# Two-stream cross-attention with a quantised and a GELU feed-forward layer

A Trainium2 kernel in raw Bass, and a series of changes to it. Each change is traced through the code, then its result is given.

One block per engine runs a two-stage pipeline in which `steps` gives layer 0 batch `i` and layer 1 batch `i - 1`: two peeled trips, a `Fori` loop from 2 to `B`, and a closing trip. Later `steps_b` runs the second feed-forward over groups of `GB` batches. Data sits in slices of one SBUF arena handed out by `take`, and matmuls go through eight PSUM banks, with fp32 operands split into fp16 high and low parts. Order comes from semaphores: `filled` and `read` for each bank, `Signal` counts for each batch, and a `Chain` that makes an engine wait for its own previous instruction. Pool fills its constants at the start with thirteen instructions, each counted on `const_ready`.

## The inputs

The reference program's inputs, by name, type and shape:

~~~text
x: float32 [16, 256, 512]
ctx_768: float32 [16, 256, 384]
L0_xattn_Wq: float32 [512, 512]
L0_xattn_bq: float32 [512]
L0_xattn_Wk: float32 [384, 512]
L0_xattn_bk: float32 [512]
L0_xattn_Wv: float32 [384, 512]
L0_xattn_bv: float32 [512]
L0_xattn_Wo: float32 [512, 512]
L0_xattn_bo: float32 [512]
L0_xattn_ln_gamma: float32 [512]
L0_xattn_ln_beta: float32 [512]
L0_ffn_weight: float32 [512, 512]
L1_xattn_Wq: float32 [512, 512]
L1_xattn_bq: float32 [512]
L1_xattn_Wk: float32 [384, 512]
L1_xattn_bk: float32 [512]
L1_xattn_Wv: float32 [384, 512]
L1_xattn_bv: float32 [512]
L1_xattn_Wo: float32 [512, 512]
L1_xattn_bo: float32 [512]
L1_ffn_W1: float32 [2048, 512]
L1_ffn_b1: float32 [2048]
L1_ffn_W2: float32 [512, 2048]
L1_ffn_b2: float32 [512]
~~~

## The kernel

This version passes the check below. Parts that the changes do not touch are left out, as marked.

~~~python
from contextlib import ExitStack
import numpy as np
import concourse.bass as bass
from concourse import mybir
P = 128
F32 = mybir.dt.float32
F16 = mybir.dt.float16
I32 = mybir.dt.int32
ACT = mybir.ActivationFunctionType
ALU = mybir.AluOpType
AX_X = mybir.AxisListType.X
B, S, D, CD = 16, 256, 512, 384
H, HD = 16, 32
FF = 2048
NT = S // P
DC, CC, FC = D // P, CD // P, FF // P
EPS = 1e-5
SCALE = HD ** -0.5
CLAMP = 1e4
MAGIC = 1.5 * 2.0 ** 23
WS = 64.0
QS = 32.0
HAD = float(np.float32(1.0 / np.sqrt(D)))
QW = 3 * HD
VP = 66
OW = 33
HG = 4
GB = 2
BT = GB * NT
PREP = 8
class Signal:
    def __init__(self, sem, per_batch):
        self.sem, self.per_batch = sem, per_batch
    def at(self, b, k=None):
        return b * self.per_batch + (self.per_batch if k is None else k)
class Chain:
    def __init__(self, eng, sem):
        self.eng, self.sem, self.n, self.offset = eng, sem, 0, 0
    def __call__(self, ins):
        ins.then_inc(self.sem, 1)
        self.n += 1
        self.eng.wait_ge(self.sem, self.offset + self.n)
# ... lines 43 to 69 left out
POOLS = {"T": (0, 1, 4), "J": (2, 3, 7, 5, 6), "S0": (4, 1), "S1": (5, 6), "O": (2, 3, 7, 0)}
class Use:
    def __init__(self, bank, filled_at, free_at, read_at):
        self.bank, self.filled_at, self.free_at, self.read_at = bank, filled_at, free_at, read_at
# ... lines 74 to 88 left out
_COUNTS = {k: plan(k, [[0] * 8] * 2, None)[1] for k in ((0,), (0, 1))}
def plus(base, counts, times=1):
    return [[a + times * n for a, n in zip(x, y)] for x, y in zip(base, counts)]
def steps(eng, emit, chain=None):
    both = _COUNTS[(0, 1)]
    base = [[0] * 8] * 2
    emit((0,), 0, plan((0,), base, None)[0])
    base = plus(base, _COUNTS[(0,)])
    before = chain.n if chain else 0
    emit((0, 1), 1, plan((0, 1), base, None)[0])
    base = plus(base, both)
    per = chain.n - before if chain else 0
    with eng.Fori(2, B) as i:
        if chain:
            chain.offset = (i - 2) * per
        since = {n: (i - 2) * n for n in sorted({n for x in both for n in x})}
        emit((0, 1), i, plan((0, 1), base, [[since[n] for n in x] for x in both])[0])
    if chain:
        chain.offset = 0
        chain.n += per * (B - 3)
    base = plus(base, both, B - 2)
    emit((1,), B, plan((1,), base, None)[0])
def xattn_ffn(nc, t):
    with ExitStack() as ctx:
        def sem(name):
            return ctx.enter_context(nc.semaphore(name))
        def dram(name, shape, dt=F32):
            return nc.dram_tensor(name, shape, dt, kind="Internal").ap()
        psum = ctx.enter_context(nc.psum_tensor("psum", [P, 8, 512], F32))
        words = 49152
        arena = ctx.enter_context(nc.sbuf_tensor("arena", [P, words], F32))
        top = [0]
        def take(n):
            top[0] += n
            assert top[0] <= words, top[0]
            return arena[:, top[0] - n:top[0]]
        def bank(n):
            return psum[:, n, :]
# ... lines 127 to 141 left out
        def tiles(ap, n=NT):
            return ap.rearrange("p (t n) -> p t n", t=n)
        X = [tiles(take(NT * D)) for _ in range(2)]
# ... lines 145 to 149 left out
        qf0 = tiles(take(NT * D))
        kv0 = take(4 * D)
        qk_raw = [take(2 * NT * H * QW // 2) for _ in range(2)]
        qks = [a.bitcast(F16).rearrange("p (j t h s d) -> p j t h s d", j=2, t=NT, h=H, s=3) for a in qk_raw]
        def qk_hi_of(l, j, k):
            return qks[l][:, j, k, :, 0:3:2 - j, :] if j == 0 else qks[l][:, j, k, :, 0:2, :]
        def qk_one_hi_of(l, j, k):
            return qks[l][:, j, k, :, 0, :]
        def qk_lo_of(l, j, k):
            return qks[l][:, j, k, :, 1 + j, :]
        vs = [take(NT * H * VP // 2).bitcast(F16).rearrange("p (t h d) -> p t h d", t=NT, h=H) for _ in range(2)]
        qkT_raw = [take(2 * H * S // 2) for _ in range(2)]
        qkT = [a.bitcast(F16).rearrange("p (j h n) -> p j h n", j=2, h=H) for a in qkT_raw]
        kv1 = qkT_raw[1][:, H * S - 3 * D:H * S]
        end_a = top[0]
        kf0 = [kv0[:, 0:D], kv0[:, D:2 * D]]
        vf0 = [kv0[:, 2 * D:3 * D], kv0[:, 3 * D:4 * D]]
        CT = tiles(kv0[:, 2 * D:2 * D + NT * CD])
        tq = kf0
        yf = vf0
        pf = [vf0, [xT_raw[1][:, 0:D], xT_raw[1][:, D:2 * D]]]
        xp = qf0
        NP = 3
        ph = [qk_raw[l][:, 0:NP * D // 2].bitcast(F16).rearrange("p (r n) -> p r n", r=NP) for l in range(2)]
        pl = [qk_raw[l][:, NP * D // 2:NP * D].bitcast(F16).rearrange("p (r n) -> p r n", r=NP) for l in range(2)]
        nq = tiles(qk_raw[0][:, 0:NT * D // 2].bitcast(F16))
        nT = qk_raw[0][:, NT * D // 2:NT * D].bitcast(F16).rearrange("p (c n) -> p c n", c=DC)
        sm = [0]
        def tiny(n):
            sm[0] += n
            return small[:, sm[0] - n:sm[0]]
# ... lines 181 to 214 left out
        NG = 4
# ... lines 216 to 222 left out
        def batch(d, b):
            return d[b] if isinstance(b, int) else d[bass.ds(b, 1)].rearrange("a p t d -> p (a t) d")
        filled = [sem(f"bank{n}_filled") for n in range(8)]
        read = [sem(f"bank{n}_read") for n in range(8)]
        CONSTS = 13
# ... lines 228 to 237 left out
        def signals(name, *per_batch):
            return [Signal(sem(f"{name}_{l}"), k) for l, k in enumerate(per_batch)]
# ... lines 240 to 287 left out
        def later(eng, s, value):
            if not isinstance(value, int) or value > 0:
                eng.wait_ge(s, value)
        def g_lo_wait(eng, s, f):
            later(eng, g_lo[f % 2], s * (FC // 2) + f // 2 + 1)
# ... lines 293 to 309 left out
        def all_read(eng, uses):
            for u in {u.bank: u for u in uses}.values():
                eng.wait_ge(read[u.bank], u.read_at)
        def heads(ap):
            return ap.rearrange("p (h d) -> p h d", h=H)
        block = ctx.enter_context(nc.Block())
        W = [(l, m) for l in range(2) for m in "qkvo"]
# ... lines 317 to 368 left out
            def load(s, slot):
                for g in range(GB):
                    sp.dma_start(Xb[slot][:, g * NT:(g + 1) * NT, :], batch(x2d, s * GB + g)).then_inc(xb_loaded[slot], 16)
            def store(s, slot):
                sp.wait_ge(yb_ready, s * BT + BT)
                for g in range(GB):
                    sp.dma_start(batch(od, s * GB + g), Xb[slot][:, g * NT:(g + 1) * NT, :]).then_inc(yb_stored, 16)
# ... lines 376 to 387 left out
        def _(pool):
            chain = Chain(pool, pool_step)
            gp = nc.gpsimd
            gp.memset(ident, 0.0).then_inc(const_ready, 1)
            gp.memset(identh, 0.0).then_inc(const_ready, 1)
            pool.wait_ge(const_ready, 2)
            for m in (ident, identh):
                gp.affine_select(out=m, in_=m, compare_op=ALU.not_equal, fill=1.0, base=0,
                                 pattern=[[-1, P]], channel_multiplier=1).then_inc(const_ready, 1)
            for ap, value in ((half4, -0.5), (eps4, EPS), (qs4, QS), (had4, HAD)):
                gp.memset(ap, value).then_inc(const_ready, 1)
            gp.memset(one4, -1.0).then_inc(const_ready, 1)
            gp.memset(magic, MAGIC).then_inc(const_ready, 1)
            gp.memset(one_col, 1.0).then_inc(const_ready, 1)
            for l in range(2):
                gp.memset(vs[l][:, :, :, HD:HD + 2], 1.0).then_inc(const_ready, 1)
            pool.wait_ge(const_ready, CONSTS)
            pool.wait_ge(consts_loaded, 16 * (len(row_names) + 1))
            def rstd(name, ts):
                at = slice(ts[0], ts[0] + len(ts))
                chain(gp.tensor_tensor(tmp[name][:, at], mv[name][:, at, 1], eps4[:, at], ALU.add))
                return gp.tensor_tensor(rs[name][:, at], tmp[name][:, at], half4[:, at], ALU.pow)
            def step(streams, i, use):
                bs = {0: i, 1: i - 1}
                for l in streams:
# ... lines 413 to 416 left out
                    bias = rows["L0_xattn_ln_beta" if l == 0 else "L1_xattn_bo"]
                    gp.tensor_tensor(X[l], X[l], bias.unsqueeze(1).to_broadcast([P, NT, D]), ALU.add).then_inc(xbias[l].sem, 1)
                for l in streams:
                    b = bs[l]
                    vf = vf0 if l == 0 else [kv1[:, 2 * D:3 * D]] * 2
                    if l == 0:
                        pool.wait_ge(guarded.sem, guarded.at(b))
                        chain(gp.tensor_tensor(tmp["N"], ssq, half4, ALU.pow))
                        gp.tensor_tensor(rn, tmp["N"], qs4, ALU.mult).then_inc(norms.sem, 1)
                    for k in range(NT):
                        pool.wait_ge(v_hi[l].sem, v_hi[l].at(b, k + 1))
                        gp.tensor_tensor(vs[l][:, k, :, HD + 2:VP], heads(vf[k]), vs[l][:, k, :, 0:HD],
                                         ALU.subtract).then_inc(v_lo[l].sem, 1)
                    if l == 0:
                        pool.wait_ge(qk_hi[0].sem, qk_hi[0].at(b))
                        pool.wait_ge(qk_lo[0].sem, qk_lo[0].at(b))
                        gp.tensor_tensor(qf0, qf0, rows["L0_xattn_bo"].unsqueeze(1).to_broadcast([P, NT, D]),
                                         ALU.add).then_inc(qf_biased.sem, 1)
                for n in range(H + 1):
                    for l, h in ((1, n - 1), (0, n)):
                        if l in streams and 0 <= h < H and not lo_on_dve[l][h]:
                            b = bs[l]
                            pool.wait_ge(p_hi[l].sem, p_hi[l].at(b, h + 1))
                            if h >= NP:
                                pool.wait_ge(av_done[l].sem, av_done[l].at(b, h + 1 - NP))
                            gp.tensor_tensor(pl[l][:, h % NP, :], pf[l][h % 2], ph[l][:, h % NP, :],
                                             ALU.subtract).then_inc(p_lo_pool[l].sem, 1)
                if 0 in streams:
                    b = i
                    for k in range(NT):
                        pool.wait_ge(stats_E.sem, stats_E.at(b, k + 1))
                        rstd("E", [k]).then_inc(rstd_E.sem, 1)
                    for k in range(NT):
                        pool.wait_ge(stats_F.sem, stats_F.at(b, k + 1))
                        rstd("F", [k]).then_inc(rstd_F.sem, 1)
                    for k in range(NT):
                        pool.wait_ge(absmax.sem, absmax.at(b, k + 1))
                        chain(gp.tensor_tensor(tmp["Q"][:, k:k + 1], qsc[:, k:k + 1], one4[:, 0:1], ALU.pow))
                        gp.tensor_tensor(qrs[:, k:k + 1], tmp["Q"][:, k:k + 1], had4[:, 0:1], ALU.mult).then_inc(qscale.sem, 1)
                    for k in range(NT):
                        u = use["f0", k]
                        pool.wait_ge(read[u.bank], u.read_at)
                        gp.tensor_tensor(tq[k], tq[k], xp[:, k, :], ALU.add).then_inc(x1_ready.sem, 1)
            steps(pool, step, chain)
            def prep_b(s, slot):
                pool.wait_ge(statsB, s * BT + BT)
                chain(gp.tensor_tensor(tmp["B"], mv["B"][:, :, 1], eps4, ALU.add))
                gp.tensor_tensor(rs["B"], tmp["B"], half4, ALU.pow).then_inc(rstdB, 1)
                pool.wait_ge(xnb_ready, s * BT + BT)
                gp.tensor_tensor(Xb[slot], Xb[slot], b2_row.unsqueeze(1).to_broadcast([P, BT, D]), ALU.add).then_inc(xb_biased, 1)
            def step_b(s, slot, r, has_next):
                for f in range(FC):
                    if f % 2 == 0:
                        pool.wait_ge(g_hi, s * FC + f + 1)
                        gp.tensor_tensor(gl[:, f % NG, :], gf[f % 2], gh[:, f % NG, :], ALU.subtract).then_inc(g_lo[0], 1)
                    if f == PREP and has_next:
                        prep_b(s + 1, 1 - slot)
            prep_b(0, 0)
            steps_b(step_b, pool, chain)
        @block.scalar
        def _(act):
            sc = nc.scalar
            act.wait_ge(const_ready, CONSTS)
            for n, (l, m) in enumerate(W):
                c = wsplit[l, m].shape[2]
                act.wait_ge(w_loaded[n % 2], 16 * (n // 2 + 1))
                sc.activation(wsplit[l, m][:, 0], stage_w[n % 2][:, 0:c, :], ACT.Copy, scale=WS).then_inc(w_hi, 1)
            for c in range(DC):
                act.wait_ge(setup_pe, c + 2)
                sc.activation(tern0[:, c, :], bank(c + 1).bitcast(F16)[:, 0:D], ACT.Copy).then_inc(setup_act, 1)
            act.wait_ge(setup_pe, 1)
            sc.activation(wsc_row, bank(0), ACT.Copy).then_inc(setup_act, 1)
            act.wait_ge(setup_act, DC + 1)
            def twice(ap):
                return heads(ap).unsqueeze(2).to_broadcast([P, H, 2, HD])
            def hi(src_use, dst, sig, extra=()):
                act.wait_ge(filled[src_use.bank], src_use.filled_at)
                n = dst.shape[1]
                sc.activation(dst, bank(src_use.bank)[:, 0:n * P].rearrange("p (c n) -> p c n", c=n), ACT.Copy).then_inc(sig, 1)
            def step(streams, i, use):
                bs = {0: i, 1: i - 1}
                for l in streams:
                    for k in range(NT):
                        hi(use["x", l, k], xT[l][:, 0, :, k * P:(k + 1) * P], xT_hi[l].sem)
                    if l == 0:
                        if not (isinstance(i, int) and i == 0):
                            act.wait_ge(ctxT_copied.sem, ctxT_copied.at(i - 1))
                        for k in range(NT):
                            hi(use["c", k], cT[0][:, 0, :, k * P:(k + 1) * P], ctxT_hi.sem)
                for l in streams:
                    b = bs[l]
                    if l == 0:
                        for k in range(NT):
                            for j, src in enumerate((qf0[:, k, :], kf0[k])):
                                u = use["qkv", 0, k, j]
                                act.wait_ge(read[u.bank], u.read_at)
                                if j + 2 * k:
                                    act.wait_ge(squares.sem, squares.at(b, 2 * k + j))
                                sc.activation(xn[0][:, 0, :], src, ACT.Square, accum_out=ssq[:, 2 * k + j:2 * k + j + 1]).then_inc(squares.sem, 1)
                        act.wait_ge(norms.sem, norms.at(b))
                    for k in range(NT):
                        for j in range(2):
                            if l == 0:
                                src = (qf0[:, k, :], kf0[k])[j]
                                sc.activation(qk_hi_of(0, j, k), twice(src), ACT.Copy, scale=rn[:, 2 * k + j:2 * k + j + 1]).then_inc(qk_hi[0].sem, 1)
                            else:
                                u = use["qkv", 1, k, j]
                                act.wait_ge(read[u.bank], u.read_at)
                                sc.activation(qk_hi_of(1, j, k), twice(kv1[:, j * D:(j + 1) * D]), ACT.Copy).then_inc(qk_hi[1].sem, 1)
                for l in streams:
                    if l == 1:
                        act.wait_ge(qk_lo[1].sem, qk_lo[1].at(bs[1]))
                        act.wait_ge(v_lo[1].sem, v_lo[1].at(bs[1]))
                    for k in range(NT):
                        for j in range(2):
                            for g in range(2):
                                u = use["st", l, k, j, g]
                                act.wait_ge(filled[u.bank], u.filled_at)
                                sc.activation(qkT[l][0:QW, j, g * 8:(g + 1) * 8, k * P:(k + 1) * P],
                                              bank(u.bank).bitcast(F16)[0:QW].rearrange("p (h n) -> p h n", h=8),
                                              ACT.Copy).then_inc(read[u.bank], 1)
                for n in range(H + 1):
                    for l, h in ((1, n - 1), (0, n)):
# ... lines 540 to 543 left out
                        if l == 0:
                            act.wait_ge(filled[u.bank], u.filled_at)
                            if h == 0:
                                act.wait_ge(v_lo[0].sem, v_lo[0].at(b))
                        else:
                            act.wait_ge(shifted.sem, shifted.at(b, h + 1))
                        if h >= 2:
                            lo_wait(act, l, b, h - 2)
                        sc.activation(pf[l][h % 2], bank(u.bank), ACT.Exp,
                                      scale=SCALE / (QS * QS) if l == 0 else SCALE).then_inc(read[u.bank], 1)
# ... lines 554 to 556 left out
                if 0 in streams:
# ... lines 558 to 560 left out
                    for k in range(NT):
                        act.wait_ge(qscale.sem, qscale.at(b, k + 1))
                        u = use["had", k]
                        sc.activation(tq[k], bank(u.bank), ACT.Identity, bias=magic, scale=qrs[:, k:k + 1]).then_inc(read[u.bank], 1)
                    for k in range(NT):
                        u = use["nt", k]
                        act.wait_ge(filled[u.bank], u.filled_at)
                        sc.activation(nT[:, :, k * P:(k + 1) * P],
                                      bank(u.bank).bitcast(F16)[:, 0:D].rearrange("p (c n) -> p c n", c=DC),
                                      ACT.Copy).then_inc(read[u.bank], 1)
                    act.wait_ge(x1_ready.sem, x1_ready.at(b))
                    act.dma_start(batch(x1d, b), kv0[:, 0:2 * D].rearrange("p (t n) -> p t n", t=NT)).then_inc(x1_stored.sem, 16)
            def lo_wait(eng, l, b, h):
                if lo_on_dve[l][h]:
                    eng.wait_ge(p_lo_dve[l].sem, p_lo_dve[l].at(b, sum(lo_on_dve[l][:h + 1])))
                else:
                    eng.wait_ge(p_lo_pool[l].sem, p_lo_pool[l].at(b, h + 1 - sum(lo_on_dve[l][:h + 1])))
            steps(act, step)
            for w, dst in ((0, w1T), (1, w2T)):
                for g in range(DC * FC // 8):
                    act.wait_ge(wtr_filled, w * 8 + g + 1)
                    src = bank(g % 4).bitcast(F16)
                    if w == 0:
                        out = dst[:, g % DC, (g // DC) * 8 * P:(g // DC + 1) * 8 * P]
                        sc.activation(out, src, ACT.Copy).then_inc(wtr_read, 1)
                    else:
                        out = dst[:, (g // 4) * 8:(g // 4 + 1) * 8, (g % 4) * P:(g % 4 + 1) * P]
                        sc.activation(out, src.rearrange("p (c n) -> p c n", c=8), ACT.Copy).then_inc(wtr_read, 1)
            act.wait_ge(wb_loaded, 64)
            def prep_b(s):
                for k in range(BT):
                    act.wait_ge(xTb_filled, s * BT + k + 1)
                    sc.activation(xTb[:, 0, :, k * P:(k + 1) * P], bank(6 + k % 2).rearrange("p (c n) -> p c n", c=DC),
                                  ACT.Copy).then_inc(xTb_hi, 1)
            def step_b(s, slot, r, has_next):
                for f in range(FC):
                    act.wait_ge(h_filled, s * FC + f + 1)
                    g_lo_wait(act, s, f - 2)
                    sc.activation(gf[f % 2], bank(4 + f % 2), ACT.Gelu, bias=b1c[:, f:f + 1]).then_inc(gelu_done, 1)
                if has_next:
                    prep_b(s + 1)
            prep_b(0)
            steps_b(step_b, act)
        @block.vector
        def _(dve):
            chain = Chain(dve, dve_step)
            v = nc.vector
            dve.wait_ge(const_ready, CONSTS)
            dve.wait_ge(consts_loaded, 16 * (len(row_names) + 1))
            for n, (l, m) in enumerate(W):
                c = wsplit[l, m].shape[2]
                dve.wait_ge(w_hi, n + 1)
                v.scalar_tensor_tensor(out=wsplit[l, m][:, 1], in0=stage_w[n % 2][:, 0:c, :], scalar=WS,
                                       in1=wsplit[l, m][:, 0], op0=ALU.mult, op1=ALU.subtract).then_inc(w_split, 1)
            dve.wait_ge(w_loaded[0], 16 * (len(W) // 2 + 1))
            chain(v.tensor_reduce(wthr[:, 0:DC], stage_w[0], AX_X, ALU.add, apply_absolute_value=True))
            chain(v.tensor_scalar(wsum_rows, wthr[:, 0:DC], 1.0 / D, 1e-5, ALU.mult, ALU.max))
            v.tensor_scalar(wthr[:, 0:DC], wsum_rows, 0.5, None, ALU.mult).then_inc(setup_dve, 1)
            v.tensor_scalar(wthr[:, DC:2 * DC], wsum_rows, -0.5, None, ALU.mult).then_inc(setup_dve, 1)
            dve.wait_ge(setup_dve, 2)
            for c in range(DC):
                v.tensor_scalar(gt0[:, c, :], stage_w[0][:, c, :], wthr[:, DC + c:DC + c + 1], None, ALU.is_lt).then_inc(dve_step, 1)
                chain.n += 1
            dve.wait_ge(dve_step, chain.n)
            for c in range(DC):
                ins = v.scalar_tensor_tensor(out=tr0[:, c, :], in0=stage_w[0][:, c, :], scalar=wthr[:, c:c + 1],
                                             in1=gt0[:, c, :], op0=ALU.is_gt, op1=ALU.subtract)
                if c < DC - 1:
                    chain(ins)
            ins.then_inc(setup_dve, 1)
            dve.wait_ge(setup_act, DC + 1)
            def ln_stats(name, src, k, sig):
                v.bn_stats(st[:, 6 * k:6 * k + 6], src)
                dve.drain()
                v.bn_aggr(mv[name][:, k, :], st[:, 6 * k:6 * k + 6]).then_inc(sig, 1)
            def normalise(name, dst, src, k, sig):
                v.tensor_scalar(dst, src, mv[name][:, k, 0:1], rs[name][:, k:k + 1], ALU.subtract, ALU.mult).then_inc(sig, 1)
            def lo(u, dst, upper, hi_sig, value):
                dve.wait_ge(hi_sig, value)
                n = dst.shape[1]
                v.tensor_tensor(dst, bank(u.bank)[:, 0:n * P].rearrange("p (c n) -> p c n", c=n), upper,
                                ALU.subtract).then_inc(read[u.bank], 1)
            def step(streams, i, use):
                bs = {0: i, 1: i - 1}
                first = isinstance(i, int) and i == 0
                def cols(a, s, k):
                    return a[:, s, :, k * P:(k + 1) * P]
                for l in streams:
                    b = bs[l]
# ... lines 650 to 665 left out
                for l in streams:
# ... lines 667 to 669 left out
                    for k in range(NT):
                        for j, m in enumerate("qkv"):
# ... lines 672 to 678 left out
                                        dve.wait_ge(qk_lo[1].sem, qk_lo[1].at(b, 2 * (k - 1) + j + 1))
                                    else:
                                        dve.wait_ge(v_lo[1].sem, v_lo[1].at(b, k))
                            dve.wait_ge(filled[u.bank], u.filled_at)
                            v.scalar_tensor_tensor(out=dst, in0=bank(u.bank), scalar=1.0 / WS, in1=rows[f"L{l}_xattn_b{m}"],
                                                   op0=ALU.mult, op1=ALU.add).then_inc(read[u.bank], 1)
                            if j == 2:
                                dve.wait_ge(read[u.bank], u.read_at)
                                v.tensor_copy(vs[l][:, k, :, 0:HD], heads(dst)).then_inc(v_hi[l].sem, 1)
                        if l == 1:
                            for j in range(2):
                                dve.wait_ge(qk_hi[1].sem, qk_hi[1].at(b, 2 * k + j + 1))
                                v.tensor_tensor(qk_lo_of(1, j, k), heads(kv1[:, j * D:(j + 1) * D]),
                                                qk_one_hi_of(1, j, k), ALU.subtract).then_inc(qk_lo[1].sem, 1)
                    if l == 0:
                        dve.wait_ge(squares.sem, squares.at(b))
                        v.tensor_scalar(ssq, ssq, 1e-24, None, ALU.max).then_inc(guarded.sem, 1)
                        for k in range(NT):
                            for j in range(2):
                                dve.wait_ge(qk_hi[0].sem, qk_hi[0].at(b, 2 * k + j + 1))
                                src = (qf0[:, k, :], kf0[k])[j]
                                v.scalar_tensor_tensor(out=qk_lo_of(0, j, k), in0=heads(src),
                                                       scalar=rn[:, 2 * k + j:2 * k + j + 1], in1=qk_one_hi_of(0, j, k),
                                                       op0=ALU.mult, op1=ALU.subtract).then_inc(qk_lo[0].sem, 1)
                if 1 in streams:
                    for h in range(H):
                        u = use["mx", h]
                        dve.wait_ge(filled[u.bank], u.filled_at)
                        v.tensor_reduce(mx[:, :, h], bank(u.bank).rearrange("p (t n) -> p t n", t=NT), AX_X,
                                        ALU.max).then_inc(read[u.bank], 1)
                    dve.wait_ge(read[u.bank], u.read_at)
                    chain(v.tensor_scalar(mx, mx, CLAMP / SCALE, -CLAMP / SCALE, ALU.min, ALU.max))
                    v.tensor_scalar(mneg, mx, -1.0, None, ALU.mult).then_inc(shift_ready.sem, 1)
                for n in range(H + 4):
                    if 1 in streams and n < H:
                        u = use["s", 1, n]
                        dve.wait_ge(filled[u.bank], u.filled_at)
                        v.tensor_scalar(bank(u.bank), bank(u.bank), CLAMP / SCALE, -CLAMP / SCALE, ALU.min,
                                        ALU.max).then_inc(clipped.sem, 1)
                    for l, h in ((1, n - 1), (0, n)):
                        if l not in streams or not 0 <= h < H:
# ... lines 720 to 738 left out
                for l in streams:
                    b = bs[l]
                    dve.wait_ge(xbias[l].sem, xbias[l].at(b))
                    for k in range(NT):
                        u = use["y", l, k]
                        if l == 1:
                            dve.wait_ge(filled[u.bank], u.filled_at)
                            v.scalar_tensor_tensor(out=X[1][:, k, :], in0=bank(u.bank), scalar=1.0 / WS, in1=X[1][:, k, :],
                                                   op0=ALU.mult, op1=ALU.add).then_inc(read[u.bank], 1)
                            continue
                        if k == 0:
                            dve.wait_ge(qf_biased.sem, qf_biased.at(b))
                        dve.wait_ge(filled[u.bank], u.filled_at)
                        v.scalar_tensor_tensor(out=yf[k], in0=bank(u.bank), scalar=1.0 / WS, in1=qf0[:, k, :],
                                               op0=ALU.mult, op1=ALU.add).then_inc(read[u.bank], 1)
                        dve.wait_ge(read[u.bank], u.read_at)
                        ln_stats("E", yf[k], k, stats_E.sem)
                    if l == 0:
                        for k in range(NT):
# ... lines 758 to 760 left out
                            v.scalar_tensor_tensor(out=xp[:, k, :], in0=yf[k], scalar=rs["E"][:, k:k + 1], in1=X[0][:, k, :],
                                                   op0=ALU.mult, op1=ALU.add).then_inc(xp_ready.sem, 1)
                            dve.wait_ge(xp_ready.sem, xp_ready.at(b, k + 1))
                            ln_stats("F", xp[:, k, :], k, stats_F.sem)
                if 0 in streams:
# ... lines 766 to 771 left out
                    for k in range(NT):
# ... lines 773 to 775 left out
                        chain(v.tensor_scalar(am[:, k:k + 1], am[:, k:k + 1], HAD, 1e-5, ALU.mult, ALU.max))
                        v.tensor_scalar(qsc[:, k:k + 1], am[:, k:k + 1], 1.0 / 7.0, None, ALU.mult).then_inc(absmax.sem, 1)
                    for k in range(NT):
                        u = use["had", k]
                        dve.wait_ge(read[u.bank], u.read_at)
                        v.tensor_scalar(nq[:, k, :], tq[k], MAGIC, 7.0, ALU.subtract, ALU.min).then_inc(nq_ready.sem, 1)
                    for k in range(NT):
                        u = use["f0", k]
                        dve.wait_ge(filled[u.bank], u.filled_at)
                        v.scalar_tensor_tensor(out=tq[k], in0=bank(u.bank), scalar=qsc[:, k:k + 1], in1=wsc_row,
                                               op0=ALU.mult, op1=ALU.mult).then_inc(read[u.bank], 1)
            def attn_out(l, b, g, u):
                dve.wait_ge(av_done[l].sem, av_done[l].at(b, (g + 1) * HG))
                o = bank(u.bank)[:, 0:NT * HG * OW].rearrange("p (t h d) -> p t h d", t=NT, h=HG)
                chain(v.reciprocal(rden[l], o[:, :, :, HD]))
                dst = xn[l].rearrange("p t (h d) -> p t h d", h=H)[:, :, g * HG:(g + 1) * HG, :]
                for k in range(NT):
                    ins = v.tensor_tensor(dst[:, k], o[:, k, :, 0:HD], rden[l][:, k, :].unsqueeze(2).to_broadcast([P, HG, HD]), ALU.mult)
                    if k == NT - 1:
                        ins.then_inc(read[u.bank], 1)
            steps(dve, step, chain)
            for w in range(2):
# ... lines 798 to 800 left out
                chain(v.tensor_reduce(wab, wst.rearrange("p (c n) -> p c n", c=FC), AX_X, ALU.add, apply_absolute_value=True))
                v.tensor_reduce(wsum[:, w:w + 1], wab, AX_X, ALU.add).then_inc(wb_part, 1)
                dve.wait_ge(wb_sum, w + 1)
                chain(v.tensor_scalar(wthr[:, 0:1], bank(5)[:, 0:1], 1.0 / (D * FF), 1e-8, ALU.mult, ALU.max))
# ... lines 805 to 810 left out
            def prep_b(s, slot, r):
                dve.wait_ge(xb_loaded[slot], r * (16 * GB) + 16 * GB)
                for k in range(BT):
                    ln_stats("B", Xb[slot][:, k, :], k, statsB)
                dve.wait_ge(rstdB, s + 1)
                dve.wait_ge(statsB, s * BT + BT)
                for k in range(BT):
                    normalise("B", xnb[:, k, :], Xb[slot][:, k, :], k, xnb_ready)
            def split_b(s):
                for k in range(BT):
                    dve.wait_ge(xTb_hi, s * BT + k + 1)
                    v.tensor_tensor(xTb[:, 1, :, k * P:(k + 1) * P], bank(6 + k % 2).rearrange("p (c n) -> p c n", c=DC),
                                    xTb[:, 0, :, k * P:(k + 1) * P], ALU.subtract).then_inc(xTb_read, 1)
            def step_b(s, slot, r, has_next):
# ... lines 825 to 830 left out
                        v.tensor_tensor(gl[:, f % NG, :], gf[f % 2], gh[:, f % NG, :], ALU.subtract).then_inc(g_lo[1], 1)
                    if f == PREP and has_next:
                        prep_b(s + 1, 1 - slot, r + slot)
                if has_next:
                    split_b(s + 1)
                dve.wait_ge(xb_biased, s + 1)
                dve.wait_ge(g_used, s * FC + FC)
                for k in range(BT):
                    v.tensor_tensor(Xb[slot][:, k, :], bank(k), Xb[slot][:, k, :], ALU.add).then_inc(yb_ready, 1)
            prep_b(0, 0, 0)
            split_b(0)
            steps_b(step_b, dve, chain)
        @block.tensor
        def _(pe):
            te = nc.tensor
            pe.wait_ge(const_ready, CONSTS)
            pe.wait_ge(setup_dve, 3)
            for c in range(DC):
                mm = te.matmul(bank(0)[:, c * P:(c + 1) * P], wsum_rows[:, c:c + 1].to_broadcast([P, P]), ident,
                               start=True, stop=True)
            mm.then_inc(setup_pe, 1)
            for c in range(DC):
                for o in range(DC):
                    mm = te.transpose(bank(c + 1).bitcast(F16)[:, o * P:(o + 1) * P], tr0[:, o, c * P:(c + 1) * P], identh)
                mm.then_inc(setup_pe, 1)
            pe.wait_ge(w_split, len(W))
            pe.wait_ge(setup_act, DC + 1)
            def open_bank(u):
                if not (isinstance(u.free_at, int) and u.free_at == 0):
                    pe.wait_ge(read[u.bank], u.free_at)
            def product(out, lhs, w, k, chunks):
                for c in range(chunks):
                    x_hi, x_lo = (lhs[:, s, c, k * P:(k + 1) * P] for s in range(2))
                    te.matmul(out, x_hi, w[:, 0, c, :], start=(c == 0), stop=False)
                    te.matmul(out, x_hi, w[:, 1, c, :], start=False, stop=False)
                    mm = te.matmul(out, x_lo, w[:, 0, c, :], start=False, stop=(c == chunks - 1))
                return mm
            def turn(u, src, chunks):
                open_bank(u)
                for c in range(chunks):
                    mm = te.transpose(bank(u.bank)[:, c * P:(c + 1) * P], src[:, c * P:(c + 1) * P], ident)
                mm.then_inc(filled[u.bank], 1)
            def step(streams, i, use):
# ... lines 874 to 883 left out
                for l in streams:
# ... lines 885 to 887 left out
                    for k in range(NT):
# ... lines 889 to 893 left out
                        for j, m in enumerate("qkv"):
                            u = use["qkv", l, k, j]
                            open_bank(u)
                            src, n = (xT[l], DC) if m == "q" else (cT[l], CC)
                            product(bank(u.bank), src, wsplit[l, m], k, n).then_inc(filled[u.bank], 1)
                for l in streams:
                    b = bs[l]
# ... lines 901 to 923 left out
                for n in range(H + 3):
# ... lines 925 to 927 left out
                            pe.wait_ge(shift_ready.sem, shift_ready.at(bs[1]))
                        pe.wait_ge(clipped.sem, clipped.at(bs[1], h + 1))
                        u = use["s", 1, h]
                        out = bank(u.bank).rearrange("p (k t n) -> p k t n", k=NT, t=NT)
                        for k in range(NT):
                            mm = te.matmul(out[:, :, k, :], mneg[:, k, h:h + 1].to_broadcast([P, P]),
                                           identh.unsqueeze(1).to_broadcast([P, NT, P]), start=False, stop=True,
                                           skip_group_check=True)
                        mm.then_inc(shifted.sem, 1)
                    for l in (0, 1):
                        if l in streams and n < H:
                            u = use["s", l, n]
                            open_bank(u)
                            for k in range(NT):
                                mm = te.matmul(bank(u.bank)[:, k * S:(k + 1) * S], qkT[l][0:QW, 1, n, k * P:(k + 1) * P],
                                               qkT[l][0:QW, 0, n, :], start=(k == 0), stop=True,
                                               skip_group_check=True)
                            mm.then_inc(filled[u.bank], 1)
                    for l in (0, 1):
                        h = n - 2 - l
                        if l in streams and 0 <= h < H:
                            attend(l, bs[l], h, use["o", l, h // HG])
                for l in streams:
                    all_read(pe, [use["o", l, g] for g in range(H // HG)])
                    for k in range(NT):
                        turn(use["ot", l, k], xn[l][:, k, :], DC)
                for l in streams:
                    for k in range(NT):
                        u = use["ot", l, k]
                        pe.wait_ge(read[u.bank], u.read_at)
                        u = use["y", l, k]
                        open_bank(u)
# ... lines 960 to 1034 left out
            def turn_b(s):
                for k in range(BT):
                    pe.wait_ge(xnb_ready, s * BT + k + 1)
                    later(pe, xTb_read, s * BT + k - 1)
                    for c in range(DC):
                        mm = te.transpose(bank(6 + k % 2)[:, c * P:(c + 1) * P], xnb[:, k, c * P:(c + 1) * P], ident)
                    mm.then_inc(xTb_filled, 1)
            def up(s, f):
                later(pe, gelu_done, s * FC + f - 1)
                for c in range(DC):
                    for part in range(2):
                        mm = te.matmul(bank(4 + f % 2), w1T[:, c, f * P:(f + 1) * P], xTb[:, part, c, :],
                                       start=(c + part == 0), stop=(c + part == DC))
                mm.then_inc(h_filled, 1)
            def down(s, f):
                if f == 0:
                    later(pe, yb_ready, s * BT)
                g_lo_wait(pe, s, f)
                for k in range(BT):
                    for n, src in enumerate((gh, gl)):
                        mm = te.matmul(bank(k), src[:, f % NG, k * P:(k + 1) * P], w2T[:, f, :],
                                       start=(f + n == 0), stop=(f + n == FC))
                mm.then_inc(g_used, 1)
            def step_b(s, slot, r, has_next):
                pe.wait_ge(xTb_read, s * BT + BT)
                up(s, 0)
                up(s, 1)
                for f in range(FC):
                    if f == FC - 2 and has_next:
                        turn_b(s + 1)
                    down(s, f)
                    if f + 2 < FC:
                        up(s, f + 2)
            turn_b(0)
            steps_b(step_b, pe)
_ROWS = ["L0_xattn_bq", "L0_xattn_bk", "L0_xattn_bv", "L0_xattn_bo", "L0_xattn_ln_gamma", "L0_xattn_ln_beta",
         "L1_xattn_bq", "L1_xattn_bk", "L1_xattn_bv", "L1_xattn_bo"]
_INS = ["x", "ctx_768", "L0_xattn_Wq", "L0_xattn_Wk", "L0_xattn_Wv", "L0_xattn_Wo", "L0_ffn_weight",
        "L1_xattn_Wq", "L1_xattn_Wk", "L1_xattn_Wv", "L1_xattn_Wo", "L1_ffn_W1", "L1_ffn_b1", "L1_ffn_W2",
        "L1_ffn_b2"] + _ROWS
def hadamard_signs():
    h = np.array([[1.0]])
    while h.shape[0] < P:
        h = np.block([[h, h], [h, -h]])
    return np.concatenate([h, -h, -h, h], axis=1).astype(np.float16)
def kernel(**inputs):
# ... lines 1081 to 1087 left out
    for name, a in arrays.items():
        t[name[3:]] = nc.dram_tensor(name, a.shape, mybir.dt.from_np(a.dtype), kind="ExternalInput").ap()
    t["out"] = nc.dram_tensor("out_0", (B, S, D), F32, kind="ExternalOutput").ap()
# ... lines 1091 to 1094 left out
~~~

## The check

Each version is built for the chip and then run in the instruction-level simulator with its race detector on. The run must end, and the outputs must be finite and agree with the reference within bounds. A version can fail by a data race (a PSUM bank conflict among them), a semaphore race, a deadlock, NaN or inf, wrong values, a read of memory that it has not written, or a refusal by the build. The simulator fills memory that was never written with NaN and refuses most reads of bytes that still belong to an earlier tile.

## Change 1, to the kernel above

~~~diff
--- before.py
+++ after.py
@@ -451,8 +451,10 @@
                         rstd("F", [k]).then_inc(rstd_F.sem, 1)
                     for k in range(NT):
                         pool.wait_ge(absmax.sem, absmax.at(b, k + 1))
-                        chain(gp.tensor_tensor(tmp["Q"][:, k:k + 1], qsc[:, k:k + 1], one4[:, 0:1], ALU.pow))
-                        gp.tensor_tensor(qrs[:, k:k + 1], tmp["Q"][:, k:k + 1], had4[:, 0:1], ALU.mult).then_inc(qscale.sem, 1)
+                        chain(gp.tensor_scalar(tmp["Q"][:, k:k + 1], am[:, k:k + 1], HAD, 1e-5, ALU.mult, ALU.max))
+                        chain(gp.tensor_scalar(qsc[:, k:k + 1], tmp["Q"][:, k:k + 1], 1.0 / 7.0, None, ALU.mult))
+                        chain(gp.tensor_tensor(tmp["Q"][:, k + 2:k + 3], qsc[:, k:k + 1], one4[:, 0:1], ALU.pow))
+                        gp.tensor_scalar(qrs[:, k:k + 1], tmp["Q"][:, k + 2:k + 3], HAD, None, ALU.mult).then_inc(qscale.sem, 1)
                     for k in range(NT):
                         u = use["f0", k]
                         pool.wait_ge(read[u.bank], u.read_at)
~~~

On Pool, the change derives `qsc` and `qrs` from `am` in four steps, the first three chained, using `tmp["Q"]` columns `k` and `k + 2`, in place of the two steps that start from the `qsc` written by the Vector block. Two things are to be checked: whether `am` after `absmax` holds the value that a scaling by `HAD` expects, and whether `tmp["Q"]` has a column `k + 2` for every `k`.

Before it signals `absmax`, the Vector block runs `v.tensor_scalar(am[:, k:k + 1], am[:, k:k + 1], HAD, 1e-5, ALU.mult, ALU.max)`, which writes back over `am`, and then sets `qsc` to `am / 7`. Pool waits on `absmax`, so the `am` it reads is already scaled, and its new first step scales by `HAD` again. `HAD` is 1/sqrt(512), or 0.0442. Wherever the 1e-5 floor does not bind, the new `qsc` is 0.0442 of the right one and `qrs` is 22.6 times too large.

In `tmp["Q"]`, `k` is 0 or 1, so the steps use columns 0 and 2, then 1 and 3, each ordered by `chain`. Its width is not printed, and the finding does not rest on it.

The two errors would cancel, but a limit lies between them: `nq` is `tq - MAGIC` capped at 7.0. An entry whose scaled size equals `am` should map to 7; it now maps to 158 and is cut to 7. Vector then multiplies the `f0` bank by the shrunken `qsc`. Large positive entries lose most of their size and negative ones do not, so the layer's output is wrong.

Verdict: it gives wrong values.

Result: the version gave wrong values.

~~~text
output 0 (16, 256, 512): relative error 1.654e-01 (under 2e-2 is asked for); farthest at (7, 59, 449): 443.121826171875 for 931.9354248046875
~~~

## Change 2, to the kernel above

This one passes the check and is taken as given; a later change starts from it.

~~~diff
--- before.py
+++ after.py
@@ -605,7 +605,7 @@
         def _(dve):
             chain = Chain(dve, dve_step)
             v = nc.vector
-            dve.wait_ge(const_ready, CONSTS)
+            dve.wait_ge(const_ready, 10)
             dve.wait_ge(consts_loaded, 16 * (len(row_names) + 1))
             for n, (l, m) in enumerate(W):
                 c = wsplit[l, m].shape[2]
@@ -630,8 +630,7 @@
             ins.then_inc(setup_dve, 1)
             dve.wait_ge(setup_act, DC + 1)
             def ln_stats(name, src, k, sig):
-                v.bn_stats(st[:, 6 * k:6 * k + 6], src)
-                dve.drain()
+                chain(v.bn_stats(st[:, 6 * k:6 * k + 6], src))
                 v.bn_aggr(mv[name][:, k, :], st[:, 6 * k:6 * k + 6]).then_inc(sig, 1)
             def normalise(name, dst, src, k, sig):
                 v.tensor_scalar(dst, src, mv[name][:, k, 0:1], rs[name][:, k:k + 1], ALU.subtract, ALU.mult).then_inc(sig, 1)
~~~

## Change 3, to the kernel above

~~~diff
--- before.py
+++ after.py
@@ -460,7 +460,7 @@
             steps(pool, step, chain)
             def prep_b(s, slot):
                 pool.wait_ge(statsB, s * BT + BT)
-                chain(gp.tensor_tensor(tmp["B"], mv["B"][:, :, 1], eps4, ALU.add))
+                chain(gp.tensor_scalar(tmp["B"], mv["B"][:, :, 1], EPS, None, ALU.add))
                 gp.tensor_tensor(rs["B"], tmp["B"], half4, ALU.pow).then_inc(rstdB, 1)
                 pool.wait_ge(xnb_ready, s * BT + BT)
                 gp.tensor_tensor(Xb[slot], Xb[slot], b2_row.unsqueeze(1).to_broadcast([P, BT, D]), ALU.add).then_inc(xb_biased, 1)
@@ -476,7 +476,7 @@
         @block.scalar
         def _(act):
             sc = nc.scalar
-            act.wait_ge(const_ready, CONSTS)
+            act.wait_ge(const_ready, 10)
             for n, (l, m) in enumerate(W):
                 c = wsplit[l, m].shape[2]
                 act.wait_ge(w_loaded[n % 2], 16 * (n // 2 + 1))
~~~

The change makes `prep_b` on Pool add `EPS` as an immediate instead of adding `eps4`, and lowers the Scalar block's opening wait on `const_ready` from `CONSTS` to 10. Two things are to be checked: whether `magic` and any other constant the Scalar block reads is written once the count is 10, and whether `tmp["B"]` holds variance plus `EPS` in all `BT` columns before the `pow`.

`magic` is the tenth increment of `const_ready`: four on `ident` and `identh`, four memsets from `half4` to `had4`, then `one4` and `magic`. Only `one_col` and the two `vs` memsets come later. Between its lowered wait and `act.wait_ge(setup_pe, c + 2)`, Scalar runs only the eight `wsplit` copies, which read `stage_w` and use the immediate `WS`. The Tensor block increments `setup_pe` after its own wait for `CONSTS`, so everything after that point in Scalar follows all 13. The activation with `bias=magic` also follows a wait on `qscale`, which Pool signals from behind `pool.wait_ge(const_ready, CONSTS)`.

In `prep_b`, Pool waits for `statsB` at `s * BT + BT`, so all four `bn_aggr` results of the group are in `mv["B"]`. The new `tensor_scalar` names the same output and the same `mv["B"][:, :, 1]`, and adds to each element the value that the memset had put in `eps4`. It is still one `chain` call, so the targets on `pool_step` keep their counts, and the `pow` with `half4` starts after the sum is written. Both places hold.

Verdict: it passes the check.

Result: the version passed the check.

## Change 4, on top of change 2

This one passes the check and is taken as given; later changes start from it.

~~~diff
--- before.py
+++ after.py
@@ -162,6 +162,7 @@
         qkT = [a.bitcast(F16).rearrange("p (j h n) -> p j h n", j=2, h=H) for a in qkT_raw]
         kv1 = qkT_raw[1][:, H * S - 3 * D:H * S]
         end_a = top[0]
+        print("phase A words", end_a, "of", 192 * 256)
         kf0 = [kv0[:, 0:D], kv0[:, D:2 * D]]
         vf0 = [kv0[:, 2 * D:3 * D], kv0[:, 3 * D:4 * D]]
         CT = tiles(kv0[:, 2 * D:2 * D + NT * CD])
@@ -605,7 +606,7 @@
         def _(dve):
             chain = Chain(dve, dve_step)
             v = nc.vector
-            dve.wait_ge(const_ready, 10)
+            dve.wait_ge(const_ready, CONSTS)
             dve.wait_ge(consts_loaded, 16 * (len(row_names) + 1))
             for n, (l, m) in enumerate(W):
                 c = wsplit[l, m].shape[2]
@@ -631,6 +632,7 @@
             dve.wait_ge(setup_act, DC + 1)
             def ln_stats(name, src, k, sig):
                 chain(v.bn_stats(st[:, 6 * k:6 * k + 6], src))
+                dve.wait_ge(const_ready, CONSTS)
                 v.bn_aggr(mv[name][:, k, :], st[:, 6 * k:6 * k + 6]).then_inc(sig, 1)
             def normalise(name, dst, src, k, sig):
                 v.tensor_scalar(dst, src, mv[name][:, k, 0:1], rs[name][:, k:k + 1], ALU.subtract, ALU.mult).then_inc(sig, 1)
~~~

## Change 5, on top of change 4

~~~diff
--- before.py
+++ after.py
@@ -461,7 +461,7 @@
             steps(pool, step, chain)
             def prep_b(s, slot):
                 pool.wait_ge(statsB, s * BT + BT)
-                chain(gp.tensor_tensor(tmp["B"], mv["B"][:, :, 1], eps4, ALU.add))
+                chain(gp.tensor_scalar(tmp["B"], mv["B"][:, :, 1], EPS, None, ALU.add))
                 gp.tensor_tensor(rs["B"], tmp["B"], half4, ALU.pow).then_inc(rstdB, 1)
                 pool.wait_ge(xnb_ready, s * BT + BT)
                 gp.tensor_tensor(Xb[slot], Xb[slot], b2_row.unsqueeze(1).to_broadcast([P, BT, D]), ALU.add).then_inc(xb_biased, 1)
@@ -477,7 +477,7 @@
         @block.scalar
         def _(act):
             sc = nc.scalar
-            act.wait_ge(const_ready, CONSTS)
+            act.wait_ge(const_ready, 10)
             for n, (l, m) in enumerate(W):
                 c = wsplit[l, m].shape[2]
                 act.wait_ge(w_loaded[n % 2], 16 * (n // 2 + 1))
@@ -606,7 +606,7 @@
         def _(dve):
             chain = Chain(dve, dve_step)
             v = nc.vector
-            dve.wait_ge(const_ready, CONSTS)
+            dve.wait_ge(const_ready, 10)
             dve.wait_ge(consts_loaded, 16 * (len(row_names) + 1))
             for n, (l, m) in enumerate(W):
                 c = wsplit[l, m].shape[2]
~~~

The change makes Pool's `prep_b` add `EPS` as an immediate instead of `eps4`, and lowers the opening `const_ready` waits of the Scalar and Vector blocks from `CONSTS` to 10. Two things are to be checked: whether `magic` is written before the Scalar block uses it as a bias, and whether nothing the Vector block touches before the `CONSTS` wait in `ln_stats` depends on a later setup memset.

`magic` is the tenth of Pool's 13 increments; only `one_col` and two `vs` memsets follow. Scalar's lowered wait lets through just the eight `wsplit` copies before `act.wait_ge(setup_pe, c + 2)`, and the Tensor block signals `setup_pe` only after `pe.wait_ge(const_ready, CONSTS)`. The use of `magic` as a bias comes much later, behind a wait on `qscale`, which Pool signals after its own wait for `CONSTS`.

Vector's early instructions work on `wsplit`, `stage_w`, `wthr`, `wsum_rows`, `gt0` and `tr0`; none names `one_col` or `vs`. They end at `dve.wait_ge(setup_act, DC + 1)`. Scalar gives those five increments only after waits on `setup_pe`, so all 13 are complete there. The copies into `vs[l][:, k, :, 0:HD]` and the first `ln_stats` call both come later. No circle forms, since Tensor's wait on `setup_dve` is met by these early instructions.

In `prep_b` one `chain` call replaces one, over the same `tmp["B"]` and `mv["B"][:, :, 1]`, with `EPS` as an immediate in place of the value held in `eps4`. The `pow` still follows the completed sum.

Verdict: it passes the check.

Result: the version passed the check.
